# A change to a kernel

A Trainium2 kernel in raw Bass. Each change is traced through the code before it is run; then its result is given, and at the end why.

## The inputs

From the reference program:

~~~python
kernel_name = 'mk_flamingo_gated_d2_seqx_r8_b738f5'
~~~

The reference program's inputs, by name, type and shape:

~~~text
x: float32 [8, 128, 256]
ctx_2048: float32 [8, 128, 256]
mask_Bx1x2048_fk1: float32 [8, 1, 256]
g_xattn: float32 [2]
g_ffn: float32 [2]
L0_xattn_Wq: float32 [128, 128]
L0_xattn_bq: float32 [128]
L0_xattn_Wk: float32 [128, 128]
L0_xattn_bk: float32 [128]
L0_xattn_Wv: float32 [128, 128]
L0_xattn_bv: float32 [128]
L0_ffn_w1: float32 [1024, 256]
L0_ffn_b1: float32 [1024]
L0_ffn_w2: float32 [256, 1024]
L0_ffn_b2: float32 [256]
L1_ffn_router_w: float32 [256, 8]
L1_ffn_router_b: float32 [8]
L1_ffn_expert_w: float32 [8, 256, 256]
L1_ffn_expert_b: float32 [8, 256]
L1_ffn_out_w: float32 [256, 256]
L1_ffn_out_b: float32 [256]
~~~

## The kernel

This version passes the check below. Parts that the changes do not touch are left out, as marked.

~~~python
import concourse.bass as bass
import numpy as np
from concourse import mybir
from contextlib import ExitStack
def gated_cross_attention_blocks(nc, x_in, ctx_in, mask_rows, mask_cols, g_xattn, g_ffn,
                                 wq_t, bq_in, wk_t, bk_in, wv_t, bv_in,
                                 w1_t, b1_in, w2_t, b2_in,
                                 router_w, router_b, expert_w, expert_b, out_w, out_b, out):
    f32, bf16, u16, u32 = mybir.dt.float32, mybir.dt.bfloat16, mybir.dt.uint16, mybir.dt.uint32
    ALU, ACT, AX = mybir.AluOpType, mybir.ActivationFunctionType, mybir.AxisListType
    NB, T, F = x_in.shape
    P = 128
    H0, D0 = 16, T // 16
    H1, D1 = 16, F // 16
    NP = H0 // 2
    HID = w1_t.shape[1]
    HC = HID // P
    FC = F // P
    NE = router_w.shape[1]
    EPS_LN, EPS_Q = 1e-5, 1e-5
    SCALE0, SCALE1 = float(D0) ** -0.5, float(D1) ** -0.5
    ROUND = 12582912.0
    MASKED = -1e30
    NT, SLOTS = 6, 8
    NSTACK = 5
    def bf16_bits(v):
        u = int(np.float32(v).view(np.uint32))
        return (u + 0x7FFF + ((u >> 16) & 1)) >> 16
    def bf16_value(bits):
        return float(np.uint32(bits << 16).view(np.float32))
    neg = float(np.float32(1e6 / SCALE0))
    neg_bits = []
    for _ in range(3):
        neg_bits.append(bf16_bits(neg))
        neg -= bf16_value(neg_bits[-1])
    free_rows = np.zeros((2, D0, SLOTS - NT, F), np.uint16)
    free_rows[0, 1:4, 0] = np.array(neg_bits, np.uint16)[:, None]
    free_rows[1, 0] = bf16_bits(1.0)
    c_ident = nc.inline_tensor(np.eye(P, dtype=np.float32), "c_ident").ap()
    c_causal = nc.inline_tensor(np.triu(np.full((P, P), MASKED, np.float32), 1), "c_causal").ap()
    c_free = nc.inline_tensor(free_rows, "c_free").ap()
    c_head = nc.inline_tensor((np.arange(P)[:, None] // D1 == np.arange(P // D1)[None]).astype(np.float32),
                              "c_head").ap()
    c_iota = nc.inline_tensor(np.tile(np.arange(NE, dtype=np.float32), (P, NB)), "c_iota").ap()
    qk_rows = nc.dram_tensor("qk_rows", (2, P, SLOTS, F), bf16, kind="Internal").ap()
    maxima = nc.dram_tensor("maxima", (2, 2, NP * F), bf16, kind="Internal").ap()
    mask_less_one = nc.dram_tensor("mask_less_one", (NB, F), bf16, kind="Internal").ap()
    stack = ExitStack()
    with stack:
        def sb(name, shape, dt=f32):
            return stack.enter_context(nc.sbuf_tensor(name, shape, dt))
        def sem(name):
            return stack.enter_context(nc.semaphore(name))
        PS = stack.enter_context(nc.psum_tensor("PS", [P, 8, 512], f32))
        ident = sb("ident", [P, P])
        ident_b = sb("ident_b", [P, P], bf16)
        causal = sb("causal", [P, P])
        causal_b = sb("causal_b", [P, 4, P], bf16)
        head_of = sb("head_of", [P, P // D1])
        iota_e = sb("iota_e", [P, NB * NE])
        ones = sb("ones", [P, P])
        wq = sb("wq", [P, P])
        wk = sb("wk", [P, P])
        wv = sb("wv", [P, P])
        bq = sb("bq", [P, 1])
        bk = sb("bk", [P, 1])
        bv = sb("bv", [P, P])
        w1f = sb("w1f", [P, FC, HID])
        w2f = sb("w2f", [P, HC, F])
        w1q = sb("w1q", [P, FC, HID], bf16)
        w2q = sb("w2q", [P, HC, F], bf16)
        b1 = sb("b1", [P, HID])
        b2 = sb("b2", [P, F])
        rw = sb("rw", [P, FC, NE])
        rb = sb("rb", [P, NE])
        ew = [w[:, :, :].rearrange("p a b -> p (a b)").rearrange("p (e d) -> p e d", e=NE) for w in (w1f, w2f)]
        ow = sb("ow", [P, FC, F])
        ob = sb("ob", [P, F])
        g_raw = sb("g_raw", [P, 4])
        tg = sb("tg", [P, 4])
        wsum = sb("wsum", [P, 2])
        wtotal = sb("wtotal", [P, 2])
        wmean = sb("wmean", [P, 2])
        wscale = sb("wscale", [P, 2])
        mean127 = sb("mean127", [P, 2])
        xs = sb("xs", [P, NB, F])
        cs = sb("cs", [P, NB, F])
        stats = sb("stats", [P, 2, 6])
        mv = [sb(f"mv{n}", [P, NB, 2]) for n in range(4)]
        var_eps = sb("var_eps", [P, 4, NB])
        rstd = sb("rstd", [P, 4, NB])
        power = sb("power", [P, NB])
        xn = sb("xn", [P, 2, F])
        gate_mask = sb("gate_mask", [P, NB, F])
        src_mask = sb("src_mask", [P, NB, 2])
        mask_f = sb("mask_f", [NB, F])
        mask_b = sb("mask_b", [NB, F], bf16)
        nat = sb("nat", [P, 2 * F])
        rest = sb("rest", [P, 2 * F])
        parts = sb("parts", [P, 6, F], bf16)
        hi_parts, mid_parts, lo_parts = [parts[:, n:n + 1 + 5 - 2 * n:5 - 2 * n, :] for n in range(3)]
        qst = sb("qst", [P, NSTACK, NP, F], bf16)
        kst = sb("kst", [P, NSTACK, NP, 2, F], bf16)
        vsb = sb("vsb", [P, 2, P])
        VW = 4 * (P + D0)
        vz = sb("vz", [P, 2, 2, VW])
        oz = sb("oz", [P, VW])
        m32 = sb("m32", [P, 2, 2, NP])
        mparts = sb("mparts", [P, 2, 2, 2, NP], bf16)
        mrows = sb("mrows", [2 * H0, 2, P], bf16)
        wide = sb("wide", [P, 4 * 4 * F])
        prob = wide[:, :].rearrange("p (a f) -> p a f", a=4)
        recip_z = sb("recip_z", [P, F])
        attn = sb("attn", [P, F])
        zero = sb("zero", [P, 1])
        amax = sb("amax", [P, NB, 4])
        amax2 = sb("amax2", [P, NB, 4])
        inv1 = sb("inv1", [P, NB])
        inv2 = sb("inv2", [P, NB])
        xr = rest[:, :].rearrange("p (a f) -> p a f", a=2)
        ozs = sb("ozs", [P, 2 * F])
        xq = sb("xq", [P, NB, FC, P], bf16)
        hs = wide[:, 0:2 * HID].rearrange("p (a h) -> p a h", a=2)
        hg = wide[:, 2 * HID:4 * HID].rearrange("p (a h) -> p a h", a=2)
        hr = sb("hr", [P, 2, HID])
        hq = sb("hq", [P, 2, HC, P], bf16)
        y_ffn = sb("y_ffn", [P, F])
        flat_k = kst[:, :, :, :, :].rearrange("p a b c d -> p (a b c d)").bitcast(f32)
        flat_q = qst[:, :, :, :].rearrange("p a b c -> p (a b c)").bitcast(f32)
        NH2 = P // D1
        KA = 3
        kz = flat_k[:, 0:2 * FC * NH2 * P].rearrange("p (a c v s) -> p a c v s", a=2, c=FC, v=NH2)
        qt = nat[:, :].rearrange("p (a c t) -> p a c t", a=2, c=FC)
        kt = rest[:, 0:F].rearrange("p (c s) -> p c s", c=FC)
        dif = flat_q[:, 0:2 * H1 * P].rearrange("p (a h s) -> p a h s", a=2, h=H1)
        pt = hs[:, :, :].rearrange("p a (h t) -> p a h t", h=NH2)
        VC = 32
        vaug = sb("vaug", [P, 2, H1, VC])
        ot = hr[:, 0, 0:4 * P]
        m1 = sb("m1", [P, 2, 2, NH2])
        rz1 = sb("rz1", [P, H1])
        xn3 = ozs[:, :].rearrange("p (a f) -> p a f", a=2)
        R0 = F
        xt = sb("xt", [P, NB, FC, P])
        eb = hg[:, :, :].rearrange("p a b -> p (a b)")
        logits = sb("logits", [P, NB, NE])
        top = sb("top", [P, NB, 8])
        topi = sb("topi", [P, NB, 8], u32)
        topf = sb("topf", [P, NB, 8])
        p2 = sb("p2", [P, 4, NB])
        oh = sb("oh", [P, 2, NB, NE])
        gates = sb("gates", [P, NB, NE])
        hb = hr[:, 0, :].rearrange("p (a f) -> p a f", a=2)
        he = hr[:, 1, :].rearrange("p (a f) -> p a f", a=2)
        acc = sb("acc", [P, 2, F])
        acct = sb("acct", [P, 2, FC, P])
        yo = sb("yo", [P, 2, F])
        names = """ld_x ld_x2 ld_ctx ld_ctx2 ld_qk ld_v ld_mask ld_const ld_gate ld_w ld_rest
            free_stored st_mask masks_stored setup_zero mask_ready ident_ready gate_ready tanh_ready
            zero_lower zero_upper zero_v
            wsum_ps wtotal_ready wscale_done w1_done w2_done w1_abs ln_x ln_mv ln_rstd ln_pool
            xn_ready qk_ps v_ps nat_ready hi_ready rest_ready mid_ready v_ready split_chain split_ready stored stacked vz_ready
            s_ps s_max m_parts m_ps m_rows m_stored m_stacked t_ps prob_ready o_ps o_read z_recip o_scaled v_evac x0_ready mv1_ready rstd1
            dve_chain
            a_round a_ps a_bf h_ps h_lin h_gelu h_scales h_round h_rps h_bf y_ps y_read x1_ready mv2 rstd2 pool_chain
            c_xn c_ps c_evac c_kz c_kza c_vaug c_s c_dif c_exp c_tps c_pt c_ops c_ot c_ots c_oread x2_ready mv3 rstd3
            d_xn d_ps d_xt d_router d_chain d_e d_gates
            e_ps e_lin e_gelu e_acc e_tps e_acct e_yps e_y e_out ld_ew ld_eb""".split()
        S = {n: sem(n) for n in names}
        block = stack.enter_context(nc.Block())
        def pair(u):
            return (u % 2) * 4 + u // 2
        def both(tile):
            return tile[:, :].rearrange("p (w t) -> p w t", w=2)
        def v_place(i):
            return 0 if i == 3 else 3
        def maxima_place(i):
            return 1 if i == 3 else 5
        LAST = NB + 4
        QUANTISE_X = {(LAST - 2, 11): 0, (LAST - 2, 12): 1, (LAST - 1, 7): 2, (LAST - 1, 8): 3, (LAST - 1, 9): 4,
                      (LAST, 10): 5, (LAST, 11): 6, (LAST, 14): 7}
        TURN_X = {(LAST - 1, 2): 0, (LAST - 1, 3): 1, (LAST - 1, 6): 2, (LAST - 1, 7): 3,
                  (LAST, 2): 4, (LAST, 3): 5, (LAST, 4): 6, (LAST, 5): 7}
        def bcast(ap1d, n):
            return ap1d.partition_broadcast(n)
        @block.sync
        def _(sp):
            def load(name, *pairs):
                for dst, src in pairs:
                    sp.dma_start(dst, src).then_inc(S[name], 16)
            load("ld_x", (xs[:, 0, :], x_in[0]))
            load("ld_qk", (wq[:, :], wq_t), (wk[:, :], wk_t),
                 (bq[:, :], bq_in.rearrange("(p a) -> p a", a=1)), (bk[:, :], bk_in.rearrange("(p a) -> p a", a=1)))
            load("ld_ctx", (cs[:, 0, :], ctx_in[0]))
            load("ld_mask", (mask_f[:, :], mask_rows))
            load("ld_x2", (xs[:, 1:NB, :], x_in[1:NB].rearrange("b p f -> p b f")))
            for w in range(2):
                sp.dma_start(qk_rows[w, :, NT:SLOTS, :].rearrange("(h d) k t -> h d (k t)", d=D0).bitcast(u16),
                             c_free[w].rearrange("d k t -> d (k t)").unsqueeze(0).broadcast_to([H0, D0, (SLOTS - NT) * F]))\
                    .then_inc(S["free_stored"], 16)
            load("ld_ctx2", (cs[:, 1:NB, :], ctx_in[1:NB].rearrange("b p f -> p b f")))
            sp.wait_ge(S["mask_ready"], 1)
            sp.dma_start(mask_less_one, mask_b[:, :]).then_inc(S["st_mask"], 16)
            sp.wait_ge(S["st_mask"], 16)
            sp.wait_ge(S["free_stored"], 32)
            def store_masks(b):
                if b:
                    sp.wait_ge(S["stacked"], 48 * b)
                sp.dma_start(qk_rows[1, :, NT, :].rearrange("(h d) t -> d h t", d=D0)[1:4],
                             mask_less_one[b:b + 1, :].unsqueeze(1).broadcast_to([3, H0, F])).then_inc(S["masks_stored"], 16)
            def store_parts(b):
                sp.wait_ge(S["split_ready"], b + 1)
                both = parts[:, :, :].rearrange("p n t -> p (n t)")
                dst = qk_rows.rearrange("w p k t -> p w (k t)")
                for n0, first, far in ((0, 3, 3), (3, 2, 4), (5, 1, 5)):
                    src = bass.AP(both.tensor, both.offset, [list(both.ap[0]), [far * F, 2], [1, first * F]])
                    sp.dma_start(dst[:, :, n0 * F:(n0 + first) * F], src).then_inc(S["stored"], 16)
            def load_stacks(b):
                sp.wait_ge(S["stored"], 48 * (b + 1))
                sp.wait_ge(S["masks_stored"], 16 * (b + 1))
                if b >= NSTACK:
                    sp.wait_ge(S["t_ps"], NP * (b - NSTACK + 1))
                z = b % NSTACK
                rows = qk_rows.rearrange("w (a e d) k t -> w (e d k) a t", a=NP, e=2)
                sp.dma_start(qst[:, z], rows[0]).then_inc(S["stacked"], 16)
                for e in range(2):
                    r = slice(64 * e, 64 * e + 64)
                    sp.dma_start(kst[r, z, :, e, :], rows[1, r]).then_inc(S["stacked"], 16)
            def store_maxima(b):
                sp.wait_ge(S["m_rows"], b + 1)
                if b:
                    sp.wait_ge(S["m_stacked"], 32 * b)
                sp.dma_start(maxima.rearrange("l e (a t) -> (l e a) t", a=NP), mrows[:, :, :].rearrange("k a t -> k (a t)"))\
                    .then_inc(S["m_stored"], 16)
            def load_maxima(b):
                sp.wait_ge(S["m_stored"], 16 * (b + 1))
                sp.wait_ge(S["s_ps"], 16 * (b + 1))
                for e in range(2):
                    sp.dma_start(qst[64 * e + NT:64 * e + SLOTS, b % NSTACK].rearrange("p a f -> p (a f)"), maxima[:, e, :])\
                        .then_inc(S["m_stacked"], 16)
            for i in range(NB + 3):
                if i == 3:
                    store_maxima(0)
                    load_maxima(0)
                if i < NB:
                    store_masks(i)
                    store_parts(i)
                if i > 3:
                    store_maxima(i - 3)
                    load_maxima(i - 3)
                if i < NB:
                    load_stacks(i)
                if i == 0:
                    load("ld_const", (ident[:, :], c_ident), (src_mask[:, :, :], mask_cols),
                         (g_raw[:, 0:2], bcast(g_xattn, P)), (g_raw[:, 2:4], bcast(g_ffn, P)),
                         (causal[:, :], c_causal), (head_of[:, :], c_head), (iota_e[:, :], c_iota))
                    load("ld_v", (wv[:, :], wv_t), (bv[:, :], bcast(bv_in, P)))
                if i == 3:
                    load("ld_gate", (gate_mask[:, :, :], bcast(mask_rows, P)))
                if i == 4:
                    load("ld_w", (w1f[:, :, :], w1_t.rearrange("(c p) h -> p c h", p=P)))
                if i == 5:
                    load("ld_w", (w2f[:, :, :], w2_t.rearrange("(c p) f -> p c f", p=P)))
                if i == 6:
                    load("ld_rest", (b1[:, :], bcast(b1_in, P)), (b2[:, :], bcast(b2_in, P)),
                         (rw[:, :, :], router_w.rearrange("(c p) e -> p c e", p=P)), (rb[:, :], bcast(router_b, P)),
                         (ow[:, :, :], out_w.rearrange("(c p) f -> p c f", p=P)), (ob[:, :], bcast(out_b, P)))
            sp.wait_ge(S["w1_done"], 3)
            sp.wait_ge(S["w2_done"], 3)
            for c in range(FC):
                sp.dma_start(ew[c], expert_w[:, c * P:(c + 1) * P, :].rearrange("e p d -> p e d"))\
                    .then_inc(S["ld_ew"], 16)
            sp.wait_ge(S["h_round"], NB)
            sp.dma_start(eb.rearrange("p (e d) -> p e d", e=NE), bcast(expert_b, P)).then_inc(S["ld_eb"], 16)
            for b in range(NB):
                sp.wait_ge(S["e_y"], b + 1)
                sp.dma_start(out[b], yo[:, b % 2, :]).then_inc(S["e_out"], 16)
                sp.wait_ge(S["e_out"], 16 * (b + 1))
        @block.gpsimd
        def _(pool):
            chain = [0]
            def link(ins):
                chain[0] += 1
                ins.then_inc(S["pool_chain"], 1)
                pool.wait_ge(S["pool_chain"], chain[0])
            link(pool.memset(power[:, :], -0.5))
            def rstd_of(n, b, ready, value, done):
                pool.wait_ge(S[ready], value)
                link(pool.tensor_scalar(var_eps[:, n, b:b + 1], mv[n][:, b, 1:2], EPS_LN, None, ALU.add))
                pool.tensor_tensor(rstd[:, n, b:b + 1], var_eps[:, n, b:b + 1], power[:, 0:1], ALU.pow)\
                    .then_inc(S[done], 1)
            def split(b):
                pool.wait_ge(S["hi_ready"], b + 1)
                if b:
                    pool.wait_ge(S["stored"], 48 * b)
                pool.tensor_tensor(both(rest), both(nat), hi_parts, ALU.subtract).then_inc(S["rest_ready"], 1)
                pool.wait_ge(S["mid_ready"], b + 1)
                pool.tensor_tensor(lo_parts, both(rest), mid_parts, ALU.subtract)\
                    .then_inc(S["split_ready"], 1)
            def spread_v(b):
                pool.wait_ge(S["v_evac"], b + 1)
                if b == 0:
                    pool.wait_ge(S["zero_v"], 1)
                    pool.wait_ge(S["ld_v"], 32)
                    pool.wait_ge(S["ld_const"], 16 * 7)
                pool.tensor_tensor(vsb[:, :, :], vsb[:, :, :], bv[:, :].unsqueeze(1).broadcast_to([P, 2, P]), ALU.add)\
                    .then_inc(S["v_ready"], 1)
                pool.wait_ge(S["v_ready"], b + 1)
                if b >= 2:
                    pool.wait_ge(S["o_ps"], 8 * (b - 1))
                for st in range(2):
                    dst = vz[:, b % 2, st, :].rearrange("p (r y) -> p r y", r=4)[:, :, 0:P]\
                        .rearrange("p r (j y) -> p r j y", j=4)[:, :, :, 0:D0]
                    src = vsb[:, st, :].rearrange("p (j r d) -> p r j d", j=4, r=4)
                    pool.tensor_scalar(dst, src, src_mask[:, b, st:st + 1], None, ALU.mult)\
                        .then_inc(S["vz_ready"], 1)
            def attn_out(b):
                pool.wait_ge(S["z_recip"], b + 1)
                pool.tensor_tensor(attn[:, :], ozs[:, 0:F], recip_z[:, :], ALU.mult).then_inc(S["o_scaled"], 1)
                pool.wait_ge(S["o_scaled"], b + 1)
                if b == 0:
                    pool.wait_ge(S["gate_ready"], 1)
                link(pool.tensor_tensor(attn[:, :], attn[:, :], gate_mask[:, b, :], ALU.mult))
                pool.tensor_tensor(xs[:, b, :], xs[:, b, :], attn[:, :], ALU.add).then_inc(S["x0_ready"], 1)
            for b in range(NB):
                rstd_of(0, b, "ln_mv", b + 1, "ln_rstd")
                if b < NSTACK:
                    pool.memset(kst[0:64, b, :, 1, :].bitcast(f32), 0.0).then_inc(S["zero_lower"], 1)
                if b == 0:
                    split(0)
            link(pool.memset(vaug[:, :, :, :], 0.0))
            link(pool.memset(vaug[:, :, :, D1:D1 + 1], 1.0))
            for i in range(NB + 6):
                if 1 <= i < NB:
                    split(i)
                if i >= 6:
                    rstd_of(1, i - 6, "mv1_ready", i - 5, "rstd1")
                if 5 <= i < NB + 5:
                    attn_out(i - 5)
                if 3 <= i < NB + 3:
                    spread_v(i - 3)
            def round_hidden(b):
                pool.wait_ge(S["h_scales"], b + 1)
                if b >= 2:
                    pool.wait_ge(S["h_rps"], b - 1)
                pool.tensor_scalar(hr[:, b % 2, :], hg[:, b % 2, :], amax2[:, b, 3:4], ROUND, ALU.mult, ALU.add)\
                    .then_inc(S["h_round"], 1)
# ... lines 348 to 352 left out
            def augment_v(b):
                if b >= 2:
                    pool.wait_ge(S["c_ops"], b - 1)
                pool.tensor_copy(vaug[:, b % 2, :, 0:D1], cs[:, b, :].rearrange("p (h d) -> p h d", h=H1))\
                    .then_inc(S["c_vaug"], 1)
# ... lines 358 to 363 left out
        def _(act):
            act.wait_ge(S["setup_zero"], 1)
            for z in range(NSTACK):
                act.activation(kst[64:P, z, :, 0, :].bitcast(f32),
                               zero[64:P, 0:1].unsqueeze(2).broadcast_to([64, NP, F // 2]), ACT.Copy)\
                    .then_inc(S["zero_upper"], 1)
            def sum_magnitudes(w, src):
                act.wait_ge(S["ld_w"], 32)
                if w:
                    act.wait_ge(S["w1_abs"], w)
                act.activation(hr[:, :, :].rearrange("p a b -> p (a b)"), src[:, :, :].rearrange("p a b -> p (a b)"),
                               ACT.Abs, accum_out=wsum[:, w:w + 1]).then_inc(S["w1_abs"], 1)
            def evac_qk(b):
                act.wait_ge(S["qk_ps"], b + 1)
                if b:
                    act.wait_ge(S["split_ready"], b)
                act.activation(nat[:, 0:F], PS[:, 7, 0:F], ACT.Identity, bias=bq[:, 0:1]).then_inc(S["nat_ready"], 1)
                act.activation(nat[:, F:2 * F], PS[:, 7, F:2 * F], ACT.Identity, bias=bk[:, 0:1])\
                    .then_inc(S["nat_ready"], 1)
                act.wait_ge(S["nat_ready"], 2 * (b + 1))
                if b:
                    act.wait_ge(S["stored"], 48 * b)
                act.activation(hi_parts, both(nat), ACT.Copy).then_inc(S["hi_ready"], 1)
            def middle_parts(b):
                act.wait_ge(S["rest_ready"], b + 1)
                act.activation(mid_parts, both(rest), ACT.Copy).then_inc(S["mid_ready"], 1)
            def exps(b, u):
                n = NP * b + u
                act.wait_ge(S["t_ps"], n + 1)
                if n >= 4:
                    act.wait_ge(S["o_ps"], n // 2 * 2 - 2)
                bank = 2 + 2 * (u % 2)
                act.activation(prob[:, u % 4, :], PS[:, bank:bank + 2, :].rearrange("p a f -> p (a f)"),
                               ACT.Exp, scale=SCALE0).then_inc(S["prob_ready"], 1)
            def evac_maxima(b):
                act.wait_ge(S["m_ps"], b + 1)
                if b:
                    act.wait_ge(S["m_stored"], 16 * b)
                act.activation(mrows[:, :, :].rearrange("p a t -> p (a t)"),
                               PS[0:2 * H0, 7, 0:P].bitcast(bf16), ACT.Copy).then_inc(S["m_rows"], 1)
            def evac_v(b):
                act.wait_ge(S["v_ps"], b + 1)
                if b:
                    act.wait_ge(S["vz_ready"], 2 * b)
                act.activation(vsb[:, :, :].rearrange("p a o -> p (a o)"), PS[:, 7, 0:2 * P], ACT.Copy)\
                    .then_inc(S["v_evac"], 1)
            def evac_oz(b):
                act.wait_ge(S["o_ps"], 8 * (b + 1))
                if b:
                    act.wait_ge(S["o_scaled"], b)
                act.activation(ozs[:, :], PS[:, 6, :], ACT.Copy).then_inc(S["o_read"], 1)
            def evac_weight_sums():
                act.wait_ge(S["wsum_ps"], 1)
                act.activation(wtotal[:, :], PS[:, 7, F:F + 2], ACT.Copy).then_inc(S["wtotal_ready"], 1)
            def evac_x(b):
                act.wait_ge(S["a_ps"], b + 1)
                act.activation(xq[:, b, :, :].rearrange("p c t -> p (c t)"), PS[:, 7, 0:F], ACT.Copy, bias=-ROUND)\
                    .then_inc(S["a_bf"], 1)
            for i in range(NB + 5):
                for u in range(NP):
                    if 4 <= i < NB + 4:
                        exps(i - 4, u)
# ... lines 426 to 446 left out
            def gelu(b):
                act.wait_ge(S["h_lin"], b + 1)
                if b >= 2:
                    act.wait_ge(S["h_round"], b - 1)
                act.activation(hg[:, b % 2, :], hs[:, b % 2, :], ACT.Gelu).then_inc(S["h_gelu"], 1)
            def evac_h(b):
                act.wait_ge(S["h_rps"], b + 1)
                if b >= 2:
                    act.wait_ge(S["y_ps"], b - 1)
                act.activation(hq[:, b % 2, :, :].rearrange("p c t -> p (c t)"),
                               PS[:, 2:4, :].rearrange("p a f -> p (a f)"), ACT.Copy, bias=-ROUND)\
                    .then_inc(S["h_bf"], 1)
# ... lines 459 to 463 left out
            def evac_t(b):
                act.wait_ge(S["c_ps"], b + 1)
                if b == 0:
                    act.wait_ge(S["split_ready"], NB)
                if b >= 2:
                    act.wait_ge(S["c_s"], 2 * (b - 1))
# ... lines 470 to 476 left out
            def spread_k_a(b):
                act.wait_ge(S["c_evac"], 2 * (b + 1))
                if b == 0:
                    act.wait_ge(S["t_ps"], NP * NB)
                for v in range(KA):
                    mm = act.activation(kz[:, b % 2, :, v, :], kt, ACT.Copy, scale=head_of[:, v:v + 1])
                mm.then_inc(S["c_kza"], 1)
            def exp1(b, hf):
                act.wait_ge(S["c_dif"], 2 * b + hf + 1)
                d = dif[:, b % 2, hf * NH2:(hf + 1) * NH2, :].rearrange("p h s -> p (h s)")
                act.activation(d, d, ACT.Exp, scale=SCALE1).then_inc(S["c_exp"], 1)
            def evac_p(b, hf):
                n = 2 * b + hf
                act.wait_ge(S["c_tps"], n + 1)
                if n >= 2:
                    act.wait_ge(S["c_ops"], (n - 2) // 2 + 1)
                act.activation(pt[:, hf, :, :].rearrange("p h t -> p (h t)"),
                               PS[:, 4:6, :].rearrange("p a f -> p (a f)"), ACT.Copy).then_inc(S["c_pt"], 1)
            def evac_ot(b):
                act.wait_ge(S["c_ops"], b + 1)
                if b:
                    act.wait_ge(S["c_ots"], b)
                act.activation(ot, PS[:, 6, :], ACT.Copy).then_inc(S["c_ot"], 1)
            def evac_x3(b):
                act.wait_ge(S["d_ps"], b + 1)
                act.activation(xt[:, b, :, :].rearrange("p c t -> p (c t)"), PS[:, 7, 0:F], ACT.Copy)\
                    .then_inc(S["d_xt"], 1)
# ... lines 504 to 521 left out
            def gelu_experts(n):
                act.wait_ge(S["e_lin"], n + 1)
                if n >= 2:
                    act.wait_ge(S["e_acc"], 2 * (n - 1))
                act.activation(he[:, n % 2, :], hb[:, n % 2, :], ACT.Gelu_apprx_tanh).then_inc(S["e_gelu"], 1)
            def evac_acc(b):
                act.wait_ge(S["e_tps"], b + 1)
                if b >= 2:
                    act.wait_ge(S["e_yps"], b - 1)
                act.activation(acct[:, b % 2, :, :].rearrange("p c t -> p (c t)"), PS[:, 4, 0:F], ACT.Copy)\
                    .then_inc(S["e_acct"], 1)
# ... lines 533 to 538 left out
        def _(dve):
            chain = [0]
            def link(ins):
                chain[0] += 1
                ins.then_inc(S["dve_chain"], 1)
                dve.wait_ge(S["dve_chain"], chain[0])
            def stats_of(n, b, done):
                link(dve.bn_stats(stats[:, b % 2, :], xs[:, b, :]))
                dve.bn_aggr(mv[n][:, b, :], stats[:, b % 2, :]).then_inc(S[done], 1)
            def normalise(n, b, dst):
                return dve.tensor_scalar(dst, xs[:, b, :], mv[n][:, b, 0:1], rstd[:, n, b:b + 1],
                                         ALU.subtract, ALU.mult)
            dve.memset(zero[:, :], 0.0).then_inc(S["setup_zero"], 1)
            dve.memset(ones[:, :], 1.0)
            link(dve.memset(oz[:, :], 0.0))
            for r in range(4):
                v = oz[:, r * (P + D0):r * (P + D0) + P].rearrange("p (j y) -> p j y", j=4)[:, :, 0:D0]
                dve.memset(v, 1.0)
            def norm_x(b):
                dve.wait_ge(S["ln_rstd"], b + 1)
                if b >= 2:
                    dve.wait_ge(S["qk_ps"], b - 1)
                normalise(0, b, xn[:, b % 2, :]).then_inc(S["xn_ready"], 1)
            def row_max(b, k):
                n = 16 * b + k
                dve.wait_ge(S["s_ps"], n + 1)
                if k == 0 and b:
                    dve.wait_ge(S["m_parts"], 2 * b)
                pr, tt = k // 2, k % 2
                dve.tensor_reduce(m32[:, tt, :, pr], PS[:, k % 2, :].rearrange("p (e s) -> p e s", e=2),
                                  AX.X, ALU.max, negate=True).then_inc(S["s_max"], 1)
            def split_maxima(b):
                dve.wait_ge(S["s_max"], 16 * (b + 1))
                if b:
                    dve.wait_ge(S["m_ps"], b)
                dve.tensor_copy(mparts[:, :, 0, :, :], m32[:, :, :, :]).then_inc(S["m_parts"], 1)
                dve.wait_ge(S["m_parts"], 2 * b + 1)
                dve.tensor_tensor(mparts[:, :, 1, :, :], m32[:, :, :, :], mparts[:, :, 0, :, :], ALU.subtract)\
                    .then_inc(S["m_parts"], 1)
            def recip_sums(b):
                dve.wait_ge(S["o_read"], b + 1)
                if b:
                    dve.wait_ge(S["x0_ready"], b)
                dve.reciprocal(recip_z[:, :], ozs[:, F:2 * F]).then_inc(S["z_recip"], 1)
            def stats_x0(b):
                dve.wait_ge(S["x0_ready"], b + 1)
                stats_of(1, b, "mv1_ready")
            def weight_scales():
                dve.wait_ge(S["wtotal_ready"], 1)
                link(dve.tensor_scalar(wmean[:, :], wtotal[:, :], 1.0 / (HID * F), EPS_Q, ALU.mult, ALU.max))
                dve.tensor_scalar(mean127[:, :], wmean[:, :], 1.0 / 127.0, None, ALU.mult)
                dve.reciprocal(wscale[:, :], wmean[:, :]).then_inc(S["wscale_done"], 1)
                dve.wait_ge(S["wscale_done"], 1)
            def quantise_weights(w, src, dst, done, step):
                src = src[:, :, :].rearrange("p a b -> p (a b)")
                if step:
                    dve.wait_ge(S[done], step)
                if step == 0:
                    dve.tensor_scalar(src, src, wscale[:, w:w + 1], 1.0, ALU.mult, ALU.min).then_inc(S[done], 1)
                elif step == 1:
                    dve.tensor_scalar(src, src, -1.0, ROUND, ALU.max, ALU.add).then_inc(S[done], 1)
                else:
                    dve.tensor_scalar(dst[:, :, :].rearrange("p a b -> p (a b)"), src, ROUND, None, ALU.subtract)\
                        .then_inc(S[done], 1)
            def scales(a, inv, w, b):
                link(dve.tensor_scalar(a[:, 1:2], a[:, 0:1], EPS_Q, None, ALU.max))
                dve.tensor_scalar(inv, a[:, 1:2], mean127[:, w:w + 1], None, ALU.mult)
                link(dve.reciprocal(a[:, 2:3], a[:, 1:2]))
                return dve.tensor_scalar(a[:, 3:4], a[:, 2:3], 127.0, None, ALU.mult)
            def quantise_x(b):
                dve.wait_ge(S["rstd1"], b + 1)
                if b == 0:
                    dve.wait_ge(S["split_ready"], NB)
                    dve.wait_ge(S["qk_ps"], NB)
                link(normalise(1, b, xn[:, b % 2, :]))
                link(dve.tensor_reduce(amax[:, b, 0:1], xn[:, b % 2, :], AX.X, ALU.max, apply_absolute_value=True))
# ... lines 615 to 669 left out
            def hidden_scales(b):
                dve.wait_ge(S["h_gelu"], b + 1)
                link(dve.tensor_reduce(amax2[:, b, 0:1], hg[:, b % 2, :], AX.X, ALU.max, apply_absolute_value=True))
                scales(amax2[:, b, :], inv2[:, b:b + 1], 1, b).then_inc(S["h_scales"], 1)
            def ffn_out(b):
                dve.wait_ge(S["y_ps"], b + 1)
                dve.scalar_tensor_tensor(out=y_ffn[:, :], in0=PS[:, 6, 0:F], scalar=inv2[:, b:b + 1],
                                         in1=b2[:, :], op0=ALU.mult, op1=ALU.add).then_inc(S["y_read"], 1)
                dve.wait_ge(S["y_read"], b + 1)
                link(dve.scalar_tensor_tensor(out=xs[:, b, :], in0=y_ffn[:, :], scalar=tg[:, 2:3], in1=xs[:, b, :],
                                              op0=ALU.mult, op1=ALU.add))
                stats_of(2, b, "mv2")
# ... lines 682 to 688 left out
            def norm_1(b):
                dve.wait_ge(S["rstd2"], b + 1)
                if b >= 2:
                    dve.wait_ge(S["c_ps"], b - 1)
                normalise(2, b, xn[:, b % 2, :]).then_inc(S["c_xn"], 1)
            def spread_k(b):
                dve.wait_ge(S["c_evac"], 2 * (b + 1))
                if b == 0:
                    dve.wait_ge(S["t_ps"], NP * NB)
                if b >= 2:
                    dve.wait_ge(S["c_s"], 2 * (b - 1))
                for v in range(KA, NH2):
                    last = dve.tensor_scalar(kz[:, b % 2, :, v, :], kt, head_of[:, v:v + 1], None, ALU.mult)
                last.then_inc(S["c_kz"], 1)
            def less_max(b, hf):
                dve.wait_ge(S["c_s"], 2 * b + hf + 1)
                if b >= 2:
                    dve.wait_ge(S["c_tps"], 2 * (b - 2) + hf + 1)
                s = PS[:, 2 * hf:2 * hf + 2, :].rearrange("p a (h s) -> p (a h) s", h=4)
                link(dve.tensor_reduce(m1[:, b % 2, hf, :], s, AX.X, ALU.max))
                dve.tensor_tensor(dif[:, b % 2, hf * NH2:(hf + 1) * NH2, :], s,
                                  m1[:, b % 2, hf, :].unsqueeze(2).broadcast_to([P, NH2, P]), ALU.subtract)\
                    .then_inc(S["c_dif"], 1)
            def attn1_out(b):
                dve.wait_ge(S["c_ots"], b + 1)
                o = PS[:, 6, :].rearrange("p (h d) -> p h d", h=H1)
                link(dve.reciprocal(rz1[:, :], o[:, :, D1:D1 + 1].rearrange("p h d -> p (h d)")))
                dve.tensor_tensor(attn[:, :].rearrange("p (h d) -> p h d", h=H1), o[:, :, 0:D1],
                                  rz1[:, :].unsqueeze(2).broadcast_to([P, H1, D1]), ALU.mult).then_inc(S["c_oread"], 1)
                dve.wait_ge(S["c_oread"], b + 1)
                link(dve.scalar_tensor_tensor(out=xs[:, b, :], in0=attn[:, :], scalar=tg[:, 1:2], in1=xs[:, b, :],
                                              op0=ALU.mult, op1=ALU.add))
                stats_of(3, b, "mv3")
            def norm_3(b):
                dve.wait_ge(S["rstd3"], b + 1)
                if b >= 2:
                    dve.wait_ge(S["d_ps"], b - 1)
                normalise(3, b, xn3[:, b % 2, :]).then_inc(S["d_xn"], 1)
# ... lines 727 to 741 left out
            link(dve.tensor_tensor(logits[:, :, :], PS[:, 7, R0:R0 + NB * NE].rearrange("p (b e) -> p b e", b=NB),
                                   rb[:, :].unsqueeze(1).broadcast_to([P, NB, NE]), ALU.add))
            for b in range(NB):
                last = dve.max(top[:, b, :], logits[:, b, :])
            link(last)
            for b in range(NB):
                last = dve.max_index(topi[:, b, :], top[:, b, :], logits[:, b, :])
            link(last)
            dve.tensor_tensor(p2[:, 0, :], top[:, :, 1], top[:, :, 0], ALU.subtract).then_inc(S["d_chain"], 1)
            link(dve.tensor_copy(topf[:, :, :], topi[:, :, :]))
            io = iota_e[:, :].rearrange("p (b e) -> p b e", b=NB)
            for k in range(2):
                dve.tensor_tensor(oh[:, k, :, :], io, topf[:, :, k:k + 1].broadcast_to([P, NB, NE]), ALU.is_equal)
            dve.wait_ge(S["d_e"], 1)
            link(dve.tensor_scalar(p2[:, 2, :], p2[:, 1, :], 1.0, None, ALU.add))
            link(dve.reciprocal(p2[:, 2, :], p2[:, 2, :]))
            link(dve.tensor_tensor(p2[:, 3, :], p2[:, 1, :], p2[:, 2, :], ALU.mult))
            for k in range(2):
                link(dve.tensor_tensor(oh[:, k, :, :], oh[:, k, :, :],
                                       p2[:, 2 + k, :].unsqueeze(2).broadcast_to([P, NB, NE]), ALU.mult))
            dve.tensor_tensor(gates[:, :, :], oh[:, 0, :, :], oh[:, 1, :, :], ALU.add).then_inc(S["d_gates"], 1)
            dve.wait_ge(S["d_gates"], 1)
            dve.wait_ge(S["ld_eb"], 16)
            def expert_bias(n):
                dve.wait_ge(S["e_ps"], n + 1)
                if n >= 2:
                    dve.wait_ge(S["e_gelu"], n - 1)
                c = n % 4
                dve.tensor_tensor(hb[:, n % 2, :], PS[:, n % 4, :], eb[:, 512 * c:512 * (c + 1)], ALU.add)\
                    .then_inc(S["e_lin"], 1)
            def gate_experts(n):
                dve.wait_ge(S["e_gelu"], n + 1)
                b, c = n // 4, n % 4
                for e in range(2):
                    g = gates[:, b, 2 * c + e:2 * c + e + 1]
                    h = he[:, n % 2, e * F:(e + 1) * F]
                    if c == 0 and e == 0:
                        if b >= 2:
                            dve.wait_ge(S["e_tps"], b - 1)
                        dve.tensor_scalar(acc[:, b % 2, :], h, g, None, ALU.mult).then_inc(S["e_acc"], 1)
                    else:
                        dve.wait_ge(S["e_acc"], 2 * n + e)
                        dve.scalar_tensor_tensor(out=acc[:, b % 2, :], in0=h, scalar=g, in1=acc[:, b % 2, :],
                                                 op0=ALU.mult, op1=ALU.add).then_inc(S["e_acc"], 1)
            def result(b):
                dve.wait_ge(S["e_yps"], b + 1)
                if b >= 2:
                    dve.wait_ge(S["e_out"], 16 * (b - 1))
                link(dve.tensor_tensor(yo[:, b % 2, :], PS[:, 5, 0:F], ob[:, :], ALU.add))
                dve.scalar_tensor_tensor(out=yo[:, b % 2, :], in0=yo[:, b % 2, :], scalar=tg[:, 3:4], in1=xs[:, b, :],
                                         op0=ALU.mult, op1=ALU.add).then_inc(S["e_y"], 1)
            for n in range(4 * NB + 5):
                if n < 4 * NB:
                    expert_bias(n)
                if 1 <= n <= 4 * NB:
                    gate_experts(n - 1)
                if n >= 8 and n % 4 == 0:
                    result((n - 8) // 4)
        @block.tensor
        def _(pe):
            pe.wait_ge(S["ld_qk"], 64)
            pe.wait_ge(S["ld_ctx"], 16)
            def project_qk(b):
                pe.wait_ge(S["xn_ready"], b + 1)
                if b == 1:
                    pe.wait_ge(S["ld_ctx2"], 16)
                if b:
                    pe.wait_ge(S["nat_ready"], 2 * b)
                if b >= 4:
                    pe.wait_ge(S["m_rows"], b - 3)
                pe.matmul(PS[:, 7, 0:F], wq[:, :], xn[:, b % 2, :], start=True, stop=True)
                pe.matmul(PS[:, 7, F:2 * F], wk[:, :], cs[:, b, :], start=True, stop=True).then_inc(S["qk_ps"], 1)
            def sum_over_partitions():
                pe.wait_ge(S["w1_abs"], 2)
                pe.wait_ge(S["nat_ready"], 2 * NB)
                pe.wait_ge(S["m_rows"], NB - 3)
                pe.matmul(PS[:, 7, F:F + 2], ones[:, :], wsum[:, :], start=True, stop=True).then_inc(S["wsum_ps"], 1)
            def project_v(b):
                pe.wait_ge(S["nat_ready"], 2 * min(b + 4, NB))
                if b == 0:
                    pe.wait_ge(S["ld_v"], 32)
                if b == NB - 3:
                    pe.wait_ge(S["wtotal_ready"], 1)
                if b:
                    pe.wait_ge(S["m_rows"], b)
                for st in range(2):
                    mm = pe.matmul(PS[:, 7, st * P:(st + 1) * P], cs[:, b, st * P:(st + 1) * P], wv[:, :],
                                   start=True, stop=True)
                mm.then_inc(S["v_ps"], 1)
            def scores_for_max(b, k):
                n = 16 * b + k
                if k == 0:
                    pe.wait_ge(S["stacked"], 48 * (b + 1))
                    if b < NSTACK:
                        pe.wait_ge(S["zero_lower"], b + 1)
                        pe.wait_ge(S["zero_upper"], b + 1)
                if n >= 2:
                    pe.wait_ge(S["s_max"], n - 1)
                pr, tt = k // 2, k % 2
                z = b % NSTACK
                pe.matmul(PS[:, k % 2, :], qst[:, z, pr, tt * P:(tt + 1) * P],
                          kst[:, z, pr, :, :].rearrange("p e s -> p (e s)"), start=True, stop=True)\
                    .then_inc(S["s_ps"], 1)
            def turn_maxima(b):
                pe.wait_ge(S["m_parts"], 2 * (b + 1))
                pe.wait_ge(S["v_evac"], b + 1)
                if b == 0:
                    pe.wait_ge(S["ident_ready"], 1)
                for tt in range(2):
                    mm = pe.transpose(PS[0:2 * H0, 7, tt * 64:(tt + 1) * 64].bitcast(bf16),
                                      mparts[:, tt, :, :, :].rearrange("p a e k -> p (a e k)"), ident_b[:, :])
                mm.then_inc(S["m_ps"], 1)
            def scores_less_max(b, u):
                n = NP * b + u
                if u == 0:
                    pe.wait_ge(S["m_stacked"], 32 * (b + 1))
                if n >= 2:
                    pe.wait_ge(S["prob_ready"], n - 1)
                z, pr = b % NSTACK, pair(u)
                for st in range(2):
                    for e in range(2):
                        mm = pe.matmul(PS[:, 2 + 2 * (u % 2) + st, e * F:(e + 1) * F],
                                       kst[:, z, pr, e, st * P:(st + 1) * P], qst[:, z, pr, :], start=True, stop=True)
                mm.then_inc(S["t_ps"], 1)
            def weigh_values(b, g):
                r, st = g // 2, g % 2
                pe.wait_ge(S["prob_ready"], NP * b + 2 * r + 2)
                if g == 0:
                    pe.wait_ge(S["vz_ready"], 2 * (b + 1))
                    if b:
                        pe.wait_ge(S["o_read"], b)
                for what in range(2):
                    for j in range(4):
                        w = vz[:, b % 2, st, :] if what == 0 else oz[:, :]
                        c0 = r * P + 32 * j
                        p = prob[:, (2 * r + j // 2) % 4, st * 2 * F + (j % 2) * F:st * 2 * F + (j % 2 + 1) * F]
                        mm = pe.matmul(PS[32 * j:32 * j + 32, 6, what * F:(what + 1) * F], w[:, c0:c0 + 32], p,
                                       start=(g == 0 and what == 0), stop=(g == 7), skip_group_check=True)
                mm.then_inc(S["o_ps"], 1)
            def turn_x(b):
                pe.wait_ge(S["a_round"], b + 1)
                if b == 0:
                    pe.wait_ge(S["m_rows"], NB)
                if b:
                    pe.wait_ge(S["a_bf"], b)
                for c in range(FC):
                    mm = pe.transpose(PS[:, 7, c * P:(c + 1) * P], xr[:, b % 2, c * P:(c + 1) * P], ident[:, :])
                mm.then_inc(S["a_ps"], 1)
            for i in range(NB + 5):
                for u in range(NP):
                    if u == 0 and i < NB:
                        project_qk(i)
                    if 4 <= i < NB + 4:
                        scores_less_max(i - 4, u)
                    if 2 <= i < NB + 2:
                        scores_for_max(i - 2, 2 * u)
                    if u >= 2 and 4 <= i < NB + 4:
                        weigh_values(i - 4, u - 2)
                    if u < 2 and i >= 5:
                        weigh_values(i - 5, u + 6)
                    if 2 <= i < NB + 2:
                        scores_for_max(i - 2, 2 * u + 1)
                    if u == v_place(i) and 3 <= i < NB + 3:
                        project_v(i - 3)
                    if u == maxima_place(i) and 3 <= i < NB + 3:
                        turn_maxima(i - 3)
                    if (i, u) in TURN_X:
                        turn_x(TURN_X[i, u])
                    if i == NB and u == 1:
                        sum_over_partitions()
            def up(b):
                pe.wait_ge(S["a_bf"], b + 1)
                if b == 0:
                    pe.wait_ge(S["w1_done"], 3)
                    pe.wait_ge(S["s_max"], 16 * NB)
                if b == 1:
                    pe.wait_ge(S["prob_ready"], NP * NB)
                if b >= 2:
                    pe.wait_ge(S["h_lin"], b - 1)
                for hh in range(2):
# ... lines 922 to 925 left out
            def turn_h(b):
                pe.wait_ge(S["h_round"], b + 1)
                if b == 0:
                    pe.wait_ge(S["prob_ready"], NP * NB)
                if b:
                    pe.wait_ge(S["h_bf"], b)
                for c in range(HC):
                    mm = pe.transpose(PS[:, 2 + c // 4, (c % 4) * P:(c % 4 + 1) * P], hr[:, b % 2, c * P:(c + 1) * P],
                                      ident[:, :])
                mm.then_inc(S["h_rps"], 1)
# ... lines 936 to 1004 left out
            def turn_o(b):
                pe.wait_ge(S["c_ot"], b + 1)
                for g in range(4):
                    mm = pe.transpose(PS[:, 6, g * P:(g + 1) * P], ot[:, g * P:(g + 1) * P], ident[:, :])
                mm.then_inc(S["c_ots"], 1)
            def turn_3(b):
                pe.wait_ge(S["d_xn"], b + 1)
                pe.wait_ge(S["c_evac"], 2 * min(b + 6, NB))
                if b:
                    pe.wait_ge(S["d_xt"], b)
                for c in range(FC):
                    mm = pe.transpose(PS[:, 7, c * P:(c + 1) * P], xn3[:, b % 2, c * P:(c + 1) * P], ident[:, :])
                mm.then_inc(S["d_ps"], 1)
            def route(b):
                pe.wait_ge(S["d_xt"], max(4, min(b + 2, NB)))
                pe.wait_ge(S["c_evac"], 2 * NB)
                for c in range(FC):
                    mm = pe.matmul(PS[:, 7, R0 + b * NE:R0 + (b + 1) * NE], xt[:, b, c, :], rw[:, c, :],
                                   start=(c == 0), stop=(c == FC - 1))
                if b == NB - 1:
                    mm.then_inc(S["d_router"], 1)
# ... lines 1026 to 1060 left out
            def turn_acc(b):
                pe.wait_ge(S["e_acc"], 8 * (b + 1))
                if b:
                    pe.wait_ge(S["e_acct"], b)
                for c in range(FC):
                    mm = pe.transpose(PS[:, 4, c * P:(c + 1) * P], acc[:, b % 2, c * P:(c + 1) * P], ident[:, :])
                mm.then_inc(S["e_tps"], 1)
            def project_out(b):
                pe.wait_ge(S["e_acct"], b + 1)
                if b:
                    pe.wait_ge(S["e_y"], b)
                for c in range(FC):
                    mm = pe.matmul(PS[:, 5, 0:F], acct[:, b % 2, c, :], ow[:, c, :], start=(c == 0), stop=(c == FC - 1))
                mm.then_inc(S["e_yps"], 1)
# ... lines 1075 to 1081 left out
def _heads_in_stack_order(n_tokens, heads):
    d = n_tokens // heads
    return [64 * jj + 32 * e + 8 * r + c for jj in range(2) for r in range(4) for e in range(2) for c in range(d)]
def kernel(**inputs):
    import concourse.bacc as _bacc
# ... lines 1087 to 1089 left out
    NB, T, F = a["x"].shape
    order = _heads_in_stack_order(T, 16)
# ... lines 1092 to 1106 left out
    for name, v in laid.items():
        v = np.ascontiguousarray(v)
        arrays[f"in_{name}"] = v
        args.append(nc.dram_tensor(f"in_{name}", v.shape, _mybir.dt.from_np(v.dtype), kind="ExternalInput").ap())
    args.append(nc.dram_tensor("out_0", a["x"].shape, _mybir.dt.from_np(a["x"].dtype), kind="ExternalOutput").ap())
    gated_cross_attention_blocks(nc, *args)
    r = _run(nc, [arrays], core_ids=[0])
    return r.results[0]["out_0"]
~~~

## The check

Each version is built for the chip and then run in the instruction-level simulator with its race detector on. The run must end, and the outputs must be finite and agree with the reference within bounds. A version can fail by a data race, a semaphore race, a deadlock, NaN or inf, wrong values, a read of memory that it has not written, or a refusal by the build. The simulator fills memory that was never written with NaN and refuses most reads of bytes that still belong to an earlier tile. The race detector takes semaphore waits and drains, with what follows from them, as order. Queue order serves between TensorE's matmuls and transposes, except in the row-tile case below; on another engine it does not order a compute instruction's write after an earlier compute instruction's read, whatever the distance. It also counts as data races, when nothing orders them, two engines on one PSUM bank and 32-partition quadrant, reads included; two matmuls from different row tiles of one tiling mode into one bank and quadrant; and two Pool instructions in which different Q7 cores both read or both write the same 16 partitions, the cores being counted from each operand's start partition. A wait on an engine's compute instruction covers its earlier compute instructions. Most reads of SBUF or PSUM bytes last written under another tensor's name are refused, padding included.

## Change 1, to the kernel above

~~~diff
--- before.py
+++ after.py
@@ -42,7 +42,7 @@
     c_head = nc.inline_tensor((np.arange(P)[:, None] // D1 == np.arange(P // D1)[None]).astype(np.float32),
                               "c_head").ap()
     c_iota = nc.inline_tensor(np.tile(np.arange(NE, dtype=np.float32), (P, NB)), "c_iota").ap()
-    qk_rows = nc.dram_tensor("qk_rows", (2, P, SLOTS, F), bf16, kind="Internal").ap()
+    qk_rows = nc.dram_tensor("qk_rows", (2, 2, P, SLOTS, F), bf16, kind="Internal").ap()
     maxima = nc.dram_tensor("maxima", (2, 2, NP * F), bf16, kind="Internal").ap()
     mask_less_one = nc.dram_tensor("mask_less_one", (NB, F), bf16, kind="Internal").ap()
     stack = ExitStack()
@@ -159,7 +159,7 @@
             free_stored st_mask masks_stored setup_zero mask_ready ident_ready gate_ready tanh_ready
             zero_lower zero_upper zero_v
             wsum_ps wtotal_ready wscale_done w1_done w2_done w1_abs ln_x ln_mv ln_rstd ln_pool
-            xn_ready qk_ps v_ps nat_ready hi_ready rest_ready mid_ready v_ready split_chain split_ready stored stacked vz_ready
+            xn_ready qk_ps v_ps nat_ready hi_ready rest_ready mid_ready v_ready split_chain split_ready stored stacked_even stacked_odd vz_ready
             s_ps s_max m_parts m_ps m_rows m_stored m_stacked t_ps prob_ready o_ps o_read z_recip o_scaled v_evac x0_ready mv1_ready rstd1
             dve_chain
             a_round a_ps a_bf h_ps h_lin h_gelu h_scales h_round h_rps h_bf y_ps y_read x1_ready mv2 rstd2 pool_chain
@@ -172,6 +172,10 @@
             return (u % 2) * 4 + u // 2
         def both(tile):
             return tile[:, :].rearrange("p (w t) -> p w t", w=2)
+        def stacked(b):
+            return S["stacked_odd" if b % 2 else "stacked_even"]
+        def stacked_count(b):
+            return 48 * (b // 2 + 1)
         def v_place(i):
             return 0 if i == 3 else 3
         def maxima_place(i):
@@ -194,38 +198,42 @@
             load("ld_ctx", (cs[:, 0, :], ctx_in[0]))
             load("ld_mask", (mask_f[:, :], mask_rows))
             load("ld_x2", (xs[:, 1:NB, :], x_in[1:NB].rearrange("b p f -> p b f")))
-            for w in range(2):
-                sp.dma_start(qk_rows[w, :, NT:SLOTS, :].rearrange("(h d) k t -> h d (k t)", d=D0).bitcast(u16),
-                             c_free[w].rearrange("d k t -> d (k t)").unsqueeze(0).broadcast_to([H0, D0, (SLOTS - NT) * F]))\
-                    .then_inc(S["free_stored"], 16)
+            def store_free_rows(z):
+                for w in range(2):
+                    sp.dma_start(qk_rows[z, w, :, NT:SLOTS, :].rearrange("(h d) k t -> h d (k t)", d=D0).bitcast(u16),
+                                 c_free[w].rearrange("d k t -> d (k t)").unsqueeze(0)
+                                 .broadcast_to([H0, D0, (SLOTS - NT) * F])).then_inc(S["free_stored"], 16)
+            store_free_rows(0)
             load("ld_ctx2", (cs[:, 1:NB, :], ctx_in[1:NB].rearrange("b p f -> p b f")))
             sp.wait_ge(S["mask_ready"], 1)
             sp.dma_start(mask_less_one, mask_b[:, :]).then_inc(S["st_mask"], 16)
             sp.wait_ge(S["st_mask"], 16)
             sp.wait_ge(S["free_stored"], 32)
             def store_masks(b):
-                if b:
-                    sp.wait_ge(S["stacked"], 48 * b)
-                sp.dma_start(qk_rows[1, :, NT, :].rearrange("(h d) t -> d h t", d=D0)[1:4],
+                if b >= 2:
+                    sp.wait_ge(stacked(b - 2), stacked_count(b - 2))
+                sp.dma_start(qk_rows[b % 2, 1, :, NT, :].rearrange("(h d) t -> d h t", d=D0)[1:4],
                              mask_less_one[b:b + 1, :].unsqueeze(1).broadcast_to([3, H0, F])).then_inc(S["masks_stored"], 16)
             def store_parts(b):
                 sp.wait_ge(S["split_ready"], b + 1)
                 both = parts[:, :, :].rearrange("p n t -> p (n t)")
-                dst = qk_rows.rearrange("w p k t -> p w (k t)")
+                dst = qk_rows[b % 2].rearrange("w p k t -> p w (k t)")
                 for n0, first, far in ((0, 3, 3), (3, 2, 4), (5, 1, 5)):
                     src = bass.AP(both.tensor, both.offset, [list(both.ap[0]), [far * F, 2], [1, first * F]])
                     sp.dma_start(dst[:, :, n0 * F:(n0 + first) * F], src).then_inc(S["stored"], 16)
             def load_stacks(b):
                 sp.wait_ge(S["stored"], 48 * (b + 1))
                 sp.wait_ge(S["masks_stored"], 16 * (b + 1))
+                if b == 1:
+                    sp.wait_ge(S["free_stored"], 64)
                 if b >= NSTACK:
                     sp.wait_ge(S["t_ps"], NP * (b - NSTACK + 1))
                 z = b % NSTACK
-                rows = qk_rows.rearrange("w (a e d) k t -> w (e d k) a t", a=NP, e=2)
-                sp.dma_start(qst[:, z], rows[0]).then_inc(S["stacked"], 16)
+                rows = qk_rows[b % 2].rearrange("w (a e d) k t -> w (e d k) a t", a=NP, e=2)
+                sp.dma_start(qst[:, z], rows[0]).then_inc(stacked(b), 16)
                 for e in range(2):
                     r = slice(64 * e, 64 * e + 64)
-                    sp.dma_start(kst[r, z, :, e, :], rows[1, r]).then_inc(S["stacked"], 16)
+                    sp.dma_start(kst[r, z, :, e, :], rows[1, r]).then_inc(stacked(b), 16)
             def store_maxima(b):
                 sp.wait_ge(S["m_rows"], b + 1)
                 if b:
@@ -251,6 +259,7 @@
                 if i < NB:
                     load_stacks(i)
                 if i == 0:
+                    store_free_rows(1)
                     load("ld_const", (ident[:, :], c_ident), (src_mask[:, :, :], mask_cols),
                          (g_raw[:, 0:2], bcast(g_xattn, P)), (g_raw[:, 2:4], bcast(g_ffn, P)),
                          (causal[:, :], c_causal), (head_of[:, :], c_head), (iota_e[:, :], c_iota))
@@ -831,7 +840,7 @@
             def scores_for_max(b, k):
                 n = 16 * b + k
                 if k == 0:
-                    pe.wait_ge(S["stacked"], 48 * (b + 1))
+                    pe.wait_ge(stacked(b), stacked_count(b))
                     if b < NSTACK:
                         pe.wait_ge(S["zero_lower"], b + 1)
                         pe.wait_ge(S["zero_upper"], b + 1)
~~~

### Trace

1. The hunks, in order.
   - `qk_rows` in DRAM grows a leading dimension of 2.
   - `stacked` is replaced by `stacked_even` and `stacked_odd`.
   - The helpers `stacked(b)` and `stacked_count(b)` are added.
   - The free-row stores become `store_free_rows(z)`, called for 0 before the masks.
   - `store_masks` waits only for b >= 2, on the block two earlier, and writes `qk_rows[b % 2, 1, :, NT, :]`.
   - `store_parts` and `load_stacks` index `qk_rows[b % 2]`. `load_stacks(1)` gains a wait for `free_stored` 64.
   - `store_free_rows(1)` is issued at i == 0, after `load_stacks(0)`.
   - `scores_for_max` on the tensor engine waits on the parity semaphore.

2. Names and shapes. `qk_rows[b % 2]` has shape (2, P, SLOTS, F), the old shape, so both rearranges see the same dimensions as before. `qk_rows[z, w, :, NT:SLOTS, :]` is (128, 2, F), as `qk_rows[w, ...]` was. The extra plane is internal DRAM, so neither SBUF nor PSUM changes. One more semaphore is added to a list of somewhat over a hundred names, and the Trainium skill's overview gives 256 per core. No printed line still uses `S["stacked"]`; the omitted ones cannot be checked.

3. Counts of the parity semaphores. Each `load_stacks(b)` adds 3 × 16 = 48 to its parity. `stacked_count` gives 48 for b = 0 and 1, 96 for b = 2 and 3, and 192 for b = 6 and 7 (NB is 8 by the TURN_X table). Blocks 0, 2, 4, 6 give even totals 48, 96, 144, 192, so the values agree.

4. Could increments of block b + 2 meet the tensor engine's wait for block b? `load_stacks(2)` comes after `store_masks(2)` on the sync queue, and that holds `sp.wait_ge(stacked(b - 2), stacked_count(b - 2))`, which is even >= 48. No increment of block 2 is issued before all three of block 0 have landed. The same holds for 3 after 1 and for 7 after 5. The target 48 can be met only by block 0, so this is closed.

5. Plane reuse. `store_masks(2)` and `store_parts(2)` write plane 0, which `load_stacks(0)` read. The wait in `store_masks(2)` covers those three DMAs, and `store_parts(2)` follows it on the same queue. Block 7 writes plane 1 after the wait for block 5. `store_masks(1)` has no wait of this kind, and plane 1 has no earlier reader, so the read side is clear.

6. The counters `stored` and `masks_stored`. `load_stacks(b)` waits for `stored` 48(b + 1) and `masks_stored` 16(b + 1) before iteration b + 1 issues its own stores. The increments of consecutive blocks therefore do not mix, and the waits on `stored` in `split` and `evac_qk` keep exact targets.

7. Buffers that the old wait may have covered indirectly. `store_masks(1)` no longer waits for the stacks of block 0, so loads of blocks 0 and 1 may overlap. They fill z = 0 and z = 1, which are different parts of `qst` and `kst`. Reuse from b = 5 still waits for `t_ps`. `load_maxima(b)` waits for `s_ps` 16(b + 1), and the matmuls behind that value follow the tensor engine's wait for that block's stacks.

8. Free rows of plane 0. `store_free_rows(0)` issues two DMAs, giving `free_stored` 32. `sp.wait_ge(S["free_stored"], 32)` stands before the loop, so `store_masks(0)` cannot start until both have landed. This order matters, because the two writes overlap. The free rows of w = 1 cover slots 6 and 7 of every row, and the mask store covers slot NT = 6 of rows d = 1..3 of each head.

9. Free rows of plane 1. The sync queue around the end of i = 0 runs: `load_stacks(0)` (waits, then three DMAs), `store_free_rows(1)` (two DMAs), the `ld_const` DMAs, the `ld_v` DMAs, and then, at i = 1, `store_masks(1)`. Does any wait stand between the free-row DMA of w = 1 and that mask store?
   - `store_masks(1)` begins with `if b >= 2:`, which is false for b = 1, so it waits for nothing.
   - `load` contains only `sp.dma_start(...).then_inc(...)`.
   - The branches `i == 3` and `i > 3` do not run at i = 0 or at i = 1.
   - The only new wait, `sp.wait_ge(S["free_stored"], 64)`, is in `load_stacks(1)`, after `store_masks(1)` and `store_parts(1)` have been issued.

10. Overlap of the two writes. The free-row DMA of z = 1, w = 1 writes `qk_rows[1, 1, :, 6:8, :]` for all 128 rows. `store_masks(1)` writes `qk_rows[1, 1, :, 6, :]` in rows d = 1..3 of 16 heads, which is 48 rows of F elements. Every byte of the mask store lies inside the free-row store. The free rows put zeros there (`free_rows[1, 0]` fills only d = 0), and the mask must land last.

11. Could queue position order them? Both are issued from the sync engine. The Trainium skill's DMA page says that descriptors on one engine start in order but a later one may finish its write first, that nothing orders DMAs across the 16 engines, and that only a full completion semaphore orders them. No wait on `free_stored` above 32 precedes the mask store. The later wait for 64 orders only the read in `load_stacks(1)` after the free rows; it does not order the two writes against each other. This is a write-after-write race in DRAM on every schedule. Its effect, if zeros land last, would be a lost mask for block 1.

12. Remaining places. `store_parts(1)` writes slots 0 to 5, disjoint from the free rows. `load_stacks(1)` waits for the parts, the masks and `free_stored` 64, so no unwritten byte of plane 1 is read. Blocks 3, 5 and 7 write masks after that wait. No wait on the sync queue depends on a later item in its own queue, so no deadlock arises.

13. Weighing. The parity semaphores, plane reuse and shapes close. The unordered pair is `store_free_rows(1)` with w = 1 and `store_masks(1)`: overlapping bytes of `qk_rows[1, 1]`, with no wait between them. The detector, which takes waits and drains, with what follows from them, as order, should report it, before any comparison of values. The forecast is a data race in DRAM.

Verdict before the run: it fails with a data race (chance of passing: 4 in 100).

### Result

The version failed with a data race.

~~~text
RaceCondition: Single-core race (core 0)
WRITE(qk_rows) without proper synchronization with prior op WRITE(qk_rows) that updates free_stored to 64, but this WRITE only waited on free_stored >= 32. Both are SDMA packets (numbered per (queue, engine) ring, over the whole run, in the order their producers registered them): prior is packets on HWDGE queue of SP (qSPDynamicHW) engines 0,1,2,3,4,5,6,7,8,9,10,11,12,13,14,15 (#20 on engine 0); current is packets on HWDGE queue of SP (qSPDynamicHW) engines 0,1,2 (#30 on engine 0): the two DMAs spray these bytes over their engines differently (or the simulator does not know which engine moves  [cut]
Prior Instruction I-78 :  SP DMACopy out=[dt.uint16@qk_rows_set+787968:[[2048, 128], [1, 1], [1, 512]]] in=[dt.uint16@c_free_set+4096:[[0, 16], [512, 8], [1, 512]]] queue=qSPDynamicHW mode=Copy oob_is_err=True cce_op=AluOpType.bypass single_packet=False ant_dge_precooked=False  update:S[free_stored]+=16
Current Instruction I-88 :  SP DMACopy out=[dt.bfloat16@qk_rows_set+790016:[[2048, 3], [16384, 16], [1, 256]]] in=[dt.bfloat16@mask_less_one_set+256:[[0, 3], [0, 16], [1, 256]]] queue=qSPDynamicHW mode=Copy oob_is_err=True cce_op=AluOpType.bypass single_packet=False ant_dge_precooked=False  update:S[masks_stored]+=16
~~~

## Trying a fix

Step 9 finds this fault. I-78 is the w = 1 DMA of `store_free_rows(1)`, raising `free_stored` to 64; I-88 is `store_masks(1)`, covered only by the wait for 32. Offset 790016 lies inside the free rows starting at 787968. The wait for 64 must precede the mask store.

~~~diff
--- before.py
+++ after.py
@@ -211,4 +211,6 @@
             sp.wait_ge(S["free_stored"], 32)
             def store_masks(b):
+                if b == 1:
+                    sp.wait_ge(S["free_stored"], 64)
                 if b >= 2:
                     sp.wait_ge(stacked(b - 2), stacked_count(b - 2))
@@ -225,6 +227,4 @@
                 sp.wait_ge(S["stored"], 48 * (b + 1))
                 sp.wait_ge(S["masks_stored"], 16 * (b + 1))
-                if b == 1:
-                    sp.wait_ge(S["free_stored"], 64)
                 if b >= NSTACK:
                     sp.wait_ge(S["t_ps"], NP * (b - NSTACK + 1))
~~~

Both free-row DMAs of plane 1 are issued at i == 0, so `free_stored` reaches 64 without help from later work, and the moved wait cannot deadlock. It now precedes the mask store and, on the same queue, still precedes `load_stacks(1)`. Later odd blocks follow it too. Counts and memory are unchanged. The remaining risk is a second race hidden by the first, perhaps through an omitted line or an order the old `stacked` wait gave. Chance of passing: 91 in 100.

The patched version passed the check.

The clean run confirms that the moved wait removes the reported race and that no second fault for the check lay behind it; the patched version was not run on a chip. It cures the fault and keeps both planes and the parity semaphores. It gives up a little overlap: `store_parts(1)`, whose slots 0 to 5 are disjoint from the free rows, now also follows the wait. The printed lines show no second place to mend.

## Why change 1 failed

The deciding rule is on the Trainium skill's DMA page: the same queue does not order a later DMA's write after the first one's write, and a wait for the first DMA's full completion semaphore does. In the original kernel the single plane was protected by `sp.wait_ge(S["free_stored"], 32)` ahead of every mask store. On a chip the zeros could also land last and lose block 1's mask rows (not run).

The trace in hindsight. Step 9 decided it, and steps 10 and 11 added the overlap and the missing order. Recounted: 48 mask rows, targets 48 to 192 for the parity semaphores, and 116 semaphore names against the 256 on the core, of which some are reserved, all hold. Step 2 declares its doubt about left-out lines that might use `S["stacked"]`, and the build settles it, since the run reached the detector. Step 12's word on deadlock also rests on left-out lines, such as the one that raises `mask_ready`; the patched version, whose run ended, bears it out. The patched version differs from the failing one only in where the wait for 64 stands, and so shows that the parity semaphores and plane reuse in steps 3 to 7 satisfy the check.

To carry over. When a DRAM scratch buffer is doubled and the new copy's constant rows are stored later, check that a completion wait for that store precedes the first overlapping write, and not only the first read.
